# A change to a kernel

A Trainium2 kernel in raw Bass. Each change is traced through the code before it is run; then its result is given, and at the end why.

## The inputs

From the reference program:

~~~python
kernel_name = 'mk_gps_d1_gnn_r8_a39a78'
~~~

The reference program's inputs, by name, type and shape:

~~~text
x: float32 [6250, 256]
src: int32 [100000]
dst: int32 [100000]
L0_gnn_W: float32 [256, 256]
L0_gnn_conv_bias: float32 [256]
L0_gnn_ln_weight: float32 [256]
L0_gnn_ln_bias: float32 [256]
L0_gnn_prelu_a: float32 [1]
L0_mix_t: float32 [4]
L0_mix_w_qkv: float32 [256, 384]
L0_mix_mem_kv: float32 [2, 4, 32, 4]
L0_mix_w_out: float32 [128, 256]
L0_mix_b_out: float32 [256]
L0_mix_g_out: float32 [256]
L0_mix_g_pre: float32 [256]
L0_ffn_gamma: float32 [256]
L0_ffn_beta: float32 [256]
L0_ffn_Wr: float32 [256, 8]
L0_ffn_br: float32 [8]
L0_ffn_W1: float32 [8, 256, 512]
L0_ffn_b1: float32 [8, 512]
L0_ffn_W2: float32 [8, 512, 256]
L0_ffn_b2: float32 [8, 256]
~~~

## The kernel

This version passes the check below. Parts that the changes do not touch are left out, as marked.

~~~python
import concourse.bass as bass
from concourse import mybir
from contextlib import ExitStack
f32, i32, bf16, f16 = mybir.dt.float32, mybir.dt.int32, mybir.dt.bfloat16, mybir.dt.float16
i16 = mybir.dt.int16
ALU, ACT, AX = mybir.AluOpType, mybir.ActivationFunctionType, mybir.AxisListType
P = 128
N, E, D = 6250, 100000, 256
NX, HID, EPS = 8, 512, 1e-5
HEADS, DH, MEM = 4, 32, 4
KC = D // P
HC = HID // P
T = -(-N // P)
TAIL = N - (T - 1) * P
NP = T * P
GC = 4
GE = GC * P
NG = -(-E // GE)
GH = NG // 2
WIN = 96
NC = NG * GC
OHC = 14
AHC = 28
OHB = NC // AHC
# ... lines 25 to 34 stand in the diff
RUNS = [(min(g0 for (g0, _), k in zip(DBLK, DWB) if k == d), max(g1 for (_, g1), k in zip(DBLK, DWB) if k == d), d)
        for d in sorted(set(DWB))]
assert all((d - 1) * -(-WIN // d) < WIN for d in DWB) and list(DWB) == sorted(DWB) and T * DW <= 512
GQ = NG - ND
FIRST = (1 - GQ) % 4
ZR = 6
WC = 2
NWC = -(-T // WC)
ACCW = N + P
assert ACCW >= (N // WIN + 1) * WIN and ND < GH and NG == 2 * GH and NG == 4 * T and NC % (2 * OHC) == 0 and T % 4 == 1
PADNODE = 8191
SW = -(-N // WIN)
NTILE = (2 * N + NX * (P - 1)) // P
NSTEP = NTILE + 1
assert (NTILE - 1) % 4 == 0
IB = 7
NB = 7
assert 2 * T == 2 * NB * IB
UN = 4
U = T // UN
W1ROW = KC * HID + HC
PIECE = 250
NPIECE = N // PIECE
SPAN = 2 * PIECE
NSPAN = -(-N // SPAN)
assert NPIECE * PIECE == N
SLAB = 4 * P
NSLAB = -(-T // 4)
NPAIR = -(-T // 2)
def build(nc, a_x, a_src, a_dst, a_gw, a_cb, a_lnw, a_lnb, a_pre, a_wqkv, a_mk, a_mv, a_wout, a_bout,
          a_gout, a_gpre, a_gamma, a_beta, a_wr, a_br, a_w1, a_w2, a_b2, a_out):
    table = nc.dram_tensor("table", (N, D), f32, kind="Internal").ap()
    outside = nc.dram_tensor("outside", (P, NC), f32, kind="Internal").ap()
    ntable = nc.dram_tensor("ntable", (N, D + 2), f32, kind="Internal").ap()
    dflat = nc.dram_tensor("dflat", (NP,), f32, kind="Internal").ap()
    with ExitStack() as ctx:
        def sb(name, shape, dt=f32):
            return ctx.enter_context(nc.sbuf_tensor(name, shape, dt))
        def semaphore(phase, name):
            phase.append(nc.alloc_semaphore(name))
            return phase[-1]
        def over(phase):
            nc.clear_and_free_semaphores(phase)
            nc.all_engine_barrier()
        R1 = sb("R1", [P, T * D])
        R2 = sb("R2", [P, KC * NP])
        R3 = sb("R3", [P, KC * ACCW])
        RG = sb("RG", [P, 4 * W1ROW])
        x_all = R1[:, 0:T * D].rearrange("p (t f) -> p t f", f=D)
        zT = R2[:, :].rearrange("p (k n) -> p k n", k=KC)
        y_all = x_all
        o_all = x_all
        adj = [R1[:, b * T * P:(b + 1) * T * P].rearrange("p (j n) -> p j n", n=P) for b in range(2)]
        def o_tile(t):
            if t == T - 1 and T % 2 == 1:
                return zT[:, :, t * P:T * P]
            lo = (t - t % 2) * P
            return halved(zT[:, t % 2, lo:lo + D])
        def halved(ap):
            return ap.rearrange("p (k n) -> p k n", k=KC)
        acc = R3[:, :].rearrange("p (k n) -> p k n", k=KC)
        grows = RG[:, 0:16 * D].rearrange("p (s f) -> p s f", f=D)
        dstrel = sb("dstrel", [P, NG + 1, GC])
        dslow = R1[:, T * P:T * P + NC].rearrange("p (g c) -> p g c", c=GC)
        dall = R1[:, 0:N]
        gw = RG[:, 4 * D:6 * D].rearrange("p (k n) -> p k n", k=KC)
        fstats = RG[:, 6 * D:6 * D + KC * NPIECE * 6].rearrange("p (k i s) -> p k i s", k=KC, s=6)
        stats = RG[:, 9 * D:9 * D + 6 * T].rearrange("p (t s) -> p t s", s=6)
        mv = RG[:, 9 * D + 6 * T:9 * D + 8 * T].rearrange("p (t s) -> p t s", s=2)
        srci = sb("srci", [P, NG, GC], i32)
        base_i = sb("base_i", [1, NG], i32)
        off_i = sb("off_i", [1, GC, GH], i32)
        first_i = sb("first_i", [1, GH], i32)
        slo = sb("slo", [P, MD])
        iokey = sb("iokey", [P, T * DW], f16)
        ohk = sb("ohk", [P, 2, T * DW], bf16)
        ohs = sb("ohs", [P, 3, P], bf16)
        zrow = sb("zrow", [P, ZR, D])
        vsl = sb("vsl", [P, 2, P + 1])
        flag_i = sb("flag_i", [1, 1], i32)
        ident = sb("ident", [P, P])
        ones = sb("ones", [P, P])
        tri = sb("tri", [P, P])
        iwin = sb("iwin", [P, P])
        valid = sb("valid", [P, 1])
        wqkv = sb("wqkv", [P, KC, 384])
        gpre = sb("gpre", [P, KC])
        gamma = sb("gamma", [P, KC])
        beta = sb("beta", [P, KC])
        wr = sb("wr", [P, KC, NX])
        wout = sb("wout", [P, D])
        cw = wout
        bout = sb("bout", [P, D])
        gout = sb("gout", [P, D])
        pre = sb("pre", [P, 1])
        cbf, lnwf, lnbf = (RG[:, 16 * D + KC * k:16 * D + KC * (k + 1)] for k in range(3))
        brr = sb("brr", [P, NX])
        mk = sb("mk", [P, MEM])
        mvv = sb("mvv", [P, MEM])
        deg = sb("deg", [P, T])
        dinv = sb("dinv", [P, T])
        rstd = sb("rstd", [P, T])
        zs_s = sb("zs_s", [P, T])
        zs_b = sb("zs_b", [P, T])
        cq = sb("cq", [P, T])
        x1s = sb("x1s", [P, T])
        x1b = sb("x1b", [P, T])
        ssq = sb("ssq", [P, T])
        sa = sb("sa", [P, T])
        sc = sb("sc", [P, T])
        sd = sb("sd", [P, T])
        slot = sb("slot", [P, 4, D])
        slotb = sb("slotb", [P, 2, D])
        ksl = sb("ksl", [P, 2, P])
        esl = sb("esl", [P, 2, P])
        qsl = esl
        qtl = vsl[:, :, 0:P]
        small = sb("small", [P, 64])
        S_t = sb("S_t", [P, 2, GC, WIN])
        idxb = small[:, 56:60].bitcast(i32)
        ps = [ctx.enter_context(nc.psum_tensor(f"ps{i}", [P, 512], f32)) for i in range(8)]
        def window(k):
            return ps[k][:, 0:KC * WIN].rearrange("p (h w) -> p h w", h=KC)
        class Chain:
            def __init__(self, eng, s, start=0):
                self.eng, self.s, self.n = eng, s, start
            def done(self, ins):
                self.n = self.n + 1
                ins.then_inc(self.s, 1)
                self.eng.wait_ge(self.s, self.n)
        zflat = zrow[:, :, :].rearrange("p s f -> p (s f)")
        sflat = slot[:, :, :].rearrange("p s f -> p (s f)")
        dst_ld = zflat[:, 0:1024].bitcast(i32).rearrange("p (h e) -> p h e", h=2)
        dstf = zflat[:, 0:1024].rearrange("p (h e) -> p h e", h=2)
        src_ld = R3[:, 0:1024].bitcast(i32).rearrange("p (h e) -> p h e", h=2)
        srcf = R3[:, 0:1024].rearrange("p (h e) -> p h e", h=2)
        ends = R3[:, 1024:1024 + NC].bitcast(i32)
        hiI = R3[:, 2000:2000 + NC].bitcast(i32)
        loI = R3[:, 3000:3000 + NC].bitcast(i32)
        hiB = R3[:, 4000:4000 + NC // 2].bitcast(bf16)
        loB = R3[:, 4500:4500 + NC // 2].bitcast(bf16)
        relf = R3[:, 11600:12624].rearrange("p (h e) -> p h e", h=2)
        tmpf = sflat[:, 0:1024].rearrange("p (h e) -> p h e", h=2)
        dT = RG[:, 2048:2048 + NC].rearrange("p (g c) -> p g c", c=GC)
        slowT = RG[:, 2848:2848 + NC].rearrange("p (g c) -> p g c", c=GC)
        iox = RG[:, 0:P * AHC // 2].bitcast(bf16).rearrange("p (j c) -> p j c", c=AHC)
        ohlo = [R2[:, 2500 * k:2500 * k + P * AHC // 2].bitcast(bf16).rearrange("p (j c) -> p j c", c=AHC)
                for k in range(OHR)]
        ohhi = [R2[:, 2500 * k + 1800:2500 * k + 1800 + T * AHC // 2].bitcast(bf16).rearrange("p (j c) -> p j c", c=AHC)
                for k in range(OHR)]
        zeroB = slotb[:, 0, 0:P // 2].bitcast(bf16)
# ... lines 186 to 192 stand in the diff
        iokey_i = S_t[:, :, :, :].rearrange("p s c w -> p (s c w)").bitcast(i32)[:, 0:T * DW]
        FULL = GH * GE
        TWICE = 2 * FULL - E
        assert 0 <= TWICE < GE
        ZD, ZA = 3, 2
        ZG = ZD + ZA
        NZG = -(-(T - 1) // ZG)
        def dve_tiles(g):
            return [t for t in range(g * ZG, min(g * ZG + ZG, T)) if t % ZG < ZD]
        def act_tiles(g):
            return [t for t in range(g * ZG, min(g * ZG + ZG, T)) if t % ZG >= ZD]
        def made(tiles, t):
            return sum(len(tiles(g)) for g in range(t // ZG)) + len([u for u in tiles(t // ZG) if u <= t])
        def pair(p):
            return range(2 * p, min(2 * p + 2, T))
        EARLY = 2
        BY_DVE = 17
        later = []
        got = [semaphore(later, f"a_rows{k}") for k in range(16)]
        phase = []
        with nc.Block(no_gpsimd_drain=True) as block:
            pads = semaphore(phase, "p_pads")
            w_end = semaphore(phase, "p_edge_ends_in")
            d_in = semaphore(phase, "p_dst_in")
            e_in = semaphore(phase, "p_src_in")
            x_in = [semaphore(phase, f"p_x_in{k}") for k in range(7)]
            w_in = semaphore(phase, "p_weights_in")
            iw_ok = semaphore(phase, "p_iota")
            id_ok = semaphore(phase, "p_identity")
            blk_in = semaphore(phase, "p_block_masks")
            twice = semaphore(phase, "p_doubles_padded")
            dv = semaphore(phase, "p_dve_order")
            pl = semaphore(phase, "p_pool_order")
            iox_ok = semaphore(phase, "p_wide_iota")
            hi_ok = semaphore(phase, "p_tile_numbers")
            hb_ok = semaphore(phase, "p_tile_numbers_short")
            cast_ok = semaphore(phase, "p_edges_cast")
            tr_ok = semaphore(phase, "p_transposed")
            tr_ev = semaphore(phase, "p_transposed_copied")
            rt_ok = semaphore(phase, "p_offsets_transposed")
            rel_ev = semaphore(phase, "p_offsets_copied")
            least_ok = semaphore(phase, "p_chunk_least")
            first_ok = semaphore(phase, "p_block_first")
            rel_ok = semaphore(phase, "p_offsets_ready")
            col_ok = semaphore(phase, "p_bases_ready")
            bt_ok = semaphore(phase, "p_base_transposed")
            oh_ok = semaphore(phase, "p_onehots_ready")
            oh_free = semaphore(phase, "p_onehots_free")
            deg_ok = semaphore(phase, "p_deg_ready")
            slow_ok = semaphore(phase, "p_outside_ready")
            slow_out = semaphore(phase, "p_outside_stored")
            sum_ok = semaphore(phase, "p_sums")
            p_in = semaphore(phase, "p_product_in")
            p_root = semaphore(phase, "p_product_root")
            aff_ok = semaphore(phase, "p_affine_ready")
            val_ok = semaphore(phase, "p_values_ready")
            root_ok = semaphore(phase, "p_roots_ready")
            inv_ok = semaphore(phase, "p_inverse_roots")
            zd_ok = semaphore(phase, "p_z_by_vector")
            za_ok = semaphore(phase, "p_z_by_scalar")
            tw = semaphore(phase, "p_table_written")
            zt_ps = semaphore(phase, "p_zT_psum")
            zt_ok = semaphore(phase, "p_zT_copied")
            @block.sync
            def _(sp):
                sp.dma_start(ends[:, 0:ECOL], a_dst[0:P * ECOL].rearrange("(p e) -> p e", e=ECOL)).then_inc(w_end, 16)
                sp.wait_ge(pads, 1)
                sp.dma_start(ends[0:E - P * ECOL, ECOL:ECOL + 1],
                             a_dst[P * ECOL:E].rearrange("(p e) -> p e", e=1)).then_inc(w_end, 16)
                for src_, dst_, sem_ in ((a_dst, dst_ld, d_in), (a_src, src_ld, e_in)):
                    for h, at in enumerate((0, E - FULL)):
                        sp.dma_start(dst_[0:GH, h, :], src_[at:at + FULL].rearrange("(p e) -> p e", e=GE)).then_inc(sem_, 16)
                for k in range(7):
                    lo, hi = 7 * k, min(7 * k + 7, T - 1)
                    sp.dma_start(x_all[:, lo:hi, :],
                                 a_x[lo * P:hi * P, :].rearrange("(t p) f -> p t f", p=P)).then_inc(x_in[k], 16)
                sp.wait_ge(pads, 2)
                sp.dma_start(x_all[0:TAIL, T - 1, :], a_x[(T - 1) * P:N, :]).then_inc(x_in[6], 16)
                for d_, s_ in (
                    (wqkv[:, :, :], a_wqkv.rearrange("(k p) n -> p k n", p=P)),
# ... lines 273 to 364 left out
            def _(pool):
# ... lines 366 to 382 left out
                for a, b in DBLK:
# ... lines 384 to 423 left out
            def _(pe):
# ... lines 425 to 478 left out
                for k in range(4):
                    nc.tensor.transpose(ps[6][0:1, k * GH:(k + 1) * GH], cols[0:GH, k:k + 1], ident[0:GH, 0:GH])
                for k in range(GC + 1):
                    last = nc.tensor.transpose(ps[7][0:1, k * GH:(k + 1) * GH], cols[0:GH, 4 + k:5 + k],
# ... lines 483 to 487 left out
            def _(v):
# ... lines 489 to 535 left out
                ch.done(nc.vector.tensor_scalar(val3[:, 2 * T:3 * T], ps[7][:, 0:T], 1.0, None, ALU.add))
                v.sem_inc(val_ok, 1)
                v.wait_ge(p_root, 1)
                ch.done(nc.vector.reciprocal(inv, inv))
                ch.done(nc.vector.tensor_tensor(fix, inv, inv, ALU.mult))
                ch.done(nc.vector.tensor_tensor(fix, fix, prod, ALU.mult))
                ch.done(nc.vector.tensor_scalar(fix, fix, -0.5, 1.5, ALU.mult, ALU.add))
                ch.done(nc.vector.tensor_tensor(inv, inv, fix, ALU.mult))
                ch.done(nc.vector.tensor_tensor(zs_b[:, :], negmean, zs_s[:, :], ALU.mult))
                v.sem_inc(aff_ok, 1)
                for g in range(NZG):
                    for t in dve_tiles(g):
                        nc.vector.tensor_scalar(x_all[:, t, :], x_all[:, t, :], zs_s[:, t:t + 1], zs_b[:, t:t + 1],
                                                ALU.mult, ALU.add).then_inc(zd_ok, 1)
                v.wait_ge(root_ok, 1)
                ch.done(nc.vector.reciprocal(root3, root3))
                v.sem_inc(inv_ok, 1)
                v.wait_ge(first_ok, 1)
                ch.done(nc.vector.tensor_copy(cols[h, 8:9], ps[6][0:GH, 500:501]))
                ch.done(nc.vector.tensor_reduce(cols[h, 0:2], dstf[h, :, :], AX.X, ALU.min))
                ch.done(nc.vector.tensor_scalar(cols[h, 4:8], least[h, :], cols[h, 8:9], None, ALU.subtract))
                ch.done(nc.vector.tensor_scalar(bad[h, :], cols[h, 4:8], 0.0, None, ALU.is_lt))
                ch.done(nc.vector.tensor_scalar(cut[h, :], cols[h, 4:8], float(DLIM), None, ALU.is_gt))
                ch.done(nc.vector.tensor_tensor(bad[h, :], bad[h, :], cut[h, :], ALU.add))
                ch.done(nc.vector.scalar_tensor_tensor(cut[h, :], bad[h, :], -1e5, least[h, :], ALU.mult, ALU.add))
                ch.done(nc.vector.tensor_scalar(cut[h, :], cut[h, :], cols[h, 0:1], isd[h, 0:1], ALU.subtract,
                                                ALU.mult))
                ch.done(nc.vector.tensor_scalar(cut[h, :], cut[h, :], cols[h, 0:1], None, ALU.add))
                nc.vector.tensor_scalar(relf[h, 1, :], dstf[h, 1, :], cols[h, 1:2], None, ALU.subtract)
                for c in range(GC):
                    last = nc.vector.tensor_scalar(relf[h, 0, c * P:(c + 1) * P], dstf[h, 0, c * P:(c + 1) * P],
                                                   cut[h, c:c + 1], None, ALU.subtract)
                ch.done(last)
                v.sem_inc(rel_ok, 1)
                ch.done(nc.vector.tensor_scalar(tmpf[h, :, :], dstf[h, :, :], float(N), None, ALU.is_lt))
                ch.done(nc.vector.tensor_tensor(tmpf[h, :, :], tmpf[h, :, :], relf[h, :, :], ALU.mult))
                ch.done(nc.vector.tensor_reduce(cols[h, 2:4], tmpf[h, :, :], AX.X, ALU.max))
                ch.done(nc.vector.tensor_tensor(cols[h, 2:3], cols[h, 2:3], isd[h, 1:2], ALU.mult))
                v.sem_inc(col_ok, 1)
                v.wait_ge(rel_ev, 2)
                v.wait_ge(tr_ev, 4)
                for g0, g1, d in RUNS:
                    nc.vector.tensor_scalar(slowT[:, g0:g1, :], dstrel[:, g0:g1, :], float(d), -1e6, ALU.is_lt, ALU.mult)
                ch.done(nc.vector.tensor_scalar(slowT[:, ND:NG, :], dstrel[:, ND:NG, :], float(WIN), -1e6, ALU.is_lt,
                                                ALU.mult))
                ch.done(nc.vector.tensor_tensor(slowT, slowT, dT, ALU.add))
                v.sem_inc(slow_ok, 1)
                v.wait_ge(bt_ok, 1)
                ch.done(nc.vector.tensor_copy(base_i[0:1, :], ps[6][0:1, 0:NG]))
                ch.done(nc.vector.tensor_scalar(off_i[0:1, :, :].rearrange("p c g -> p (c g)"), ps[7][0:1, 0:GC * GH], 0.0,
                                                float(DLIM), ALU.max, ALU.min))
                ch.done(nc.vector.tensor_copy(first_i[0:1, :], ps[7][0:1, GC * GH:(GC + 1) * GH]))
                ch.done(nc.vector.tensor_reduce(small[0:1, 0:1], ps[6][0:1, NG:2 * NG], AX.X, ALU.max))
                ch.done(nc.vector.tensor_scalar(flag_i[0:1, :], small[0:1, 0:1], float(WIN), None, ALU.is_ge))
                for p in range(BY_DVE):
                    lo, hi = 2 * p * P, (2 * p + 2) * P
                    v.wait_ge(zt_ok, p + 1)
                    nc.vector.tensor_copy(acc[:, :, lo:hi], zT[:, :, lo:hi])
        over(phase)
        rs = cq
        negM = small[:, 1:2]
        mrow = slotb[:, 0, 0:P]
        emk = small[:, 4:4 + MEM]
        emT = sb("emT", [MEM, P])
        mvT = sb("mvT", [MEM, P + 1])
        cn = slotb[:, 0, P:2 * P]
        cnT = slotb[:, 1, 0:P]
        key = dstrel[:, 0:ND, :].rearrange("p g c -> p (g c)")
        zero16 = slotb[:, 1, P:2 * P].bitcast(bf16)
        spare = slot[:, 2:4, :].rearrange("p s f -> p (s f)")
        hotk = [ohk[:, 0, :], ohk[:, 1, :], spare[:, 0:222].bitcast(bf16)[:, 0:T * DW],
                spare[:, 222:444].bitcast(bf16)[:, 0:T * DW]]
        hots = [ohs[:, 0, :], ohs[:, 1, :], ohs[:, 2, :], spare[:, 444:444 + P // 2].bitcast(bf16)]
        xring = [slot[:, 0, :], slot[:, 1, :], slotb[:, 0, :]]
        XR = len(xring)
        junk = slotb[:, 1, 0:P].bitcast(bf16)
        psK = [ps[2], ps[3]]
        psD = ps[4]
        psA = [ps[5][:, 0:D], ps[6][:, 0:D]]
        psQ, psT, psO = ps[5][:, 0:P], ps[6][:, 0:P], ps[7][:, 0:D]
# ... lines 616 to 625 stand in the diff
            return range(n * (q - lo) // (hi - lo), n * (q - lo + 1) // (hi - lo))
        def quarter(seq, r):
            seq = list(seq)
            return seq[(len(seq) * r + 2) // 4:(len(seq) * (r + 1) + 2) // 4]
        def chunks(q):
            for (g0, g1), lo, hi in zip(DBLK, BUILT, BUILT[1:]):
                for m in share(q, lo, hi, (g1 - g0) * GC):
                    yield g0 * GC + m
        def products(q):
            for b in range(NDB):
                for j in share(q, USED[b], USED[b + 1], T):
                    yield b, j
        def block_rows(b):
            return adj[b % 2][:, T - KC:T, :]
        def block_of(m):
            return next(b for b, (g0, g1) in enumerate(DBLK) if m < g1 * GC)
        phase = later
        with nc.Block(no_gpsimd_drain=True) as block:
            pe_done = semaphore(phase, "a_group_multiplied")
            s_ok = semaphore(phase, "a_onehots")
            acc_ok = semaphore(phase, "a_group_added")
            key_ok = semaphore(phase, "a_chunk_onehots")
            cnt_ps = semaphore(phase, "a_chunk_counted")
            cnt_ok = semaphore(phase, "a_chunk_added")
            clear = semaphore(phase, "a_counts_cleared")
            z_in = [semaphore(phase, f"a_z_rows{k}") for k in range(ZR)]
            z_used = semaphore(phase, "a_z_rows_used")
            blk_cp = semaphore(phase, "a_block_rows_copied")
            blk_t = semaphore(phase, "a_block_turned")
            blk_ok = semaphore(phase, "a_block_added")
            k_ps = semaphore(phase, "a_keys_psum")
            k_max = semaphore(phase, "a_keys_max")
            kv_ps = semaphore(phase, "a_kv_psum")
            v_ok = semaphore(phase, "a_values_copied")
            ks_ok = semaphore(phase, "a_keys_less_max")
            ex_ok = semaphore(phase, "a_keys_exp")
            cx_ok = semaphore(phase, "a_context_added")
            m_ok = semaphore(phase, "a_max_ready")
            mem_ok = semaphore(phase, "a_memory_exp")
            mid_pe = semaphore(phase, "a_setup_products")
            mid_dve = semaphore(phase, "a_setup_vector")
            q_ps = semaphore(phase, "a_q_psum")
            q_top = semaphore(phase, "a_q_max")
            q_sub = semaphore(phase, "a_q_less_max")
            q_exp = semaphore(phase, "a_q_exp")
            q_sum = semaphore(phase, "a_q_sum")
            q_inv = semaphore(phase, "a_q_sum_inverse")
            q_n = semaphore(phase, "a_q_normed")
            qt_ps = semaphore(phase, "a_qT_psum")
            qt_ok = semaphore(phase, "a_qT_copied")
            o_ps = semaphore(phase, "a_o_psum")
            o_ok = semaphore(phase, "a_o_ready")
            sq_ok = semaphore(phase, "a_o_squared")
            xs_in = [semaphore(phase, f"a_x{k}") for k in range(XR)]
            xb_ok = semaphore(phase, "a_x_plus_norm")
            on_ok = semaphore(phase, "a_attention_normed")
            res_ok = semaphore(phase, "a_residual_summed")
            root_in = semaphore(phase, "a_root_in")
            root_ok = semaphore(phase, "a_root_done")
            dv = semaphore(phase, "a_dve_order")
            late = semaphore(phase, "a_late_weights_in")
            dr_ok = semaphore(phase, "a_dinv_rows_copied")
            dr_out = semaphore(phase, "a_dinv_rows_stored")
            da_in = semaphore(phase, "a_dinv_spread")
            @block.sync
            def _(sp):
                def z_rows(b, j):
                    i = b * T + j
                    if i >= ZR:
                        sp.wait_ge(z_used, i - ZR + 1)
                    n = P if j < T - 1 else TAIL
                    sp.dma_start(zrow[0:n, i % ZR, :], table[j * P:j * P + n, :]).then_inc(z_in[i % ZR], 16)
                def x_tile(t):
                    if t >= XR:
                        sp.wait_ge(res_ok, t - XR + 1)
                    if t < T - 1:
                        sp.dma_start(xring[t % XR], a_x[t * P:(t + 1) * P, :]).then_inc(xs_in[t % XR], 16)
                    else:
                        sp.dma_start(xring[t % XR][0:TAIL, :], a_x[t * P:N, :]).then_inc(xs_in[t % XR], 16)
                for q in range(-2, GQ - 2):
                    for b, j in products(q + 2):
                        z_rows(b, j)
                    for t in share(q + 2, D0, D1, T):
                        x_tile(t)
                    if q == B1 + 6:
# ... lines 711 to 713 left out
                sp.wait_ge(blk_t, NDB - 1)
                sp.dma_start(dall, dflat[0:N].unsqueeze(0).to_broadcast([P, N])).then_inc(da_in, 16)
                sp.wait_ge(pe_done, GQ - 2)
# ... lines 717 to 723 left out
            def _(pool):
                for q in range(EARLY, GQ):
# ... lines 726 to 734 left out
            def _(pe):
# ... lines 736 to 748 left out
                def count(m):
# ... lines 750 to 752 left out
                    wide = T * DWB[block_of(m)]
                    nc.tensor.matmul(psK[m % 2][:, 0:wide], hots[m % 4], hotk[m % 4][:, 0:wide], start=True,
                                     stop=True).then_inc(cnt_ps, 1)
                def product(b, j):
                    i = b * T + j
                    pe.wait_ge(z_in[i % ZR], i // ZR * 16 + 16)
                    if j == 0:
                        pe.wait_ge(cnt_ok, DBLK[b][1] * GC)
# ... lines 761 to 763 left out
                    nc.tensor.matmul(psD[:, 0:D], adj[b % 2][0:n, j, :], zrow[0:n, i % ZR, :], start=j == 0,
# ... lines 765 to 807 left out
                def attention(q, r):
# ... lines 809 to 835 left out
                    if q == B1 + 1 and r == 0:
                        pe.wait_ge(qt_ok, T)
                        nc.tensor.transpose(psT[0:T, :], dinv[:, :], ident[:, :]).then_inc(mid_pe, 1)
                    for s in quarter(share(q, B0, B1, T + 3), r):
# ... lines 840 to 845 left out
                for q in range(GQ):
                    if q in USED[1:]:
                        turn_block(USED.index(q) - 1)
# ... lines 849 to 857 left out
            def _(act):
                def wipe(b, j, n):
                    return act.activation(adj[b % 2][:, j:j + n, :], iwin[:, :].unsqueeze(1).to_broadcast([P, n, P]),
# ... lines 861 to 895 left out
                for q in range(GQ):
                    if q in USED[1:] and USED.index(q) - 1 < NDB - 2:
                        b = USED.index(q) - 1
# ... lines 899 to 901 left out
                    for r in range(4):
                        for b, j in quarter(products(q), r):
                            if b < NDB - 2 and j % WC == WC - 1 and j < T - 2:
# ... lines 905 to 914 left out
                        for s in quarter(share(q, B0, B1, T + 3), r):
# ... lines 916 to 921 left out
                        if q == B1 and r == 0:
# ... lines 923 to 925 left out
                        for t in quarter(share(q, D0, D1, T), r):
                            x_plus_norm(t)
            @block.vector
            def _(v):
# ... lines 930 to 945 left out
                def add_block(b, groups):
                    at = nc.vector.value_load(first_i[0:1, DBLK[b][0]:DBLK[b][0] + 1], min_val=0, max_val=N - 1)
# ... lines 948 to 951 left out
                def chunk_onehots(m):
                    if m >= 4:
                        v.wait_ge(cnt_ps, m - 3)
                    wide = T * DWB[block_of(m)]
# ... lines 956 to 958 left out
                def chunk_add(m):
# ... lines 960 to 964 left out
                    if m == DBLK[b][0] * GC:
                        v.wait_ge(clear, b + 1 if b < 2 else 2 + (b - 1) * NWC)
                    wide = DWB[b]
                    win = adj[b % 2][:, :, bass.ds(at, wide)]
# ... lines 969 to 988 left out
                def top(t):
                    return small[:, 8 + 4 * (t % 2):12 + 4 * (t % 2)]
                def tot(t):
                    return small[:, 16 + 4 * (t % 2):20 + 4 * (t % 2)]
# ... lines 993 to 1022 left out
                def attention(q, r):
                    for t in quarter(share(q, A0, A1, T), r):
                        keys_max(t)
                    if q == A1 and r == 2:
# ... lines 1027 to 1029 left out
                        ch.done(nc.vector.tensor_reduce(small[:, 0:1], psC[:, 0:P], AX.X, ALU.max))
                        ch.done(nc.vector.tensor_reduce(small[:, 2:3], mk[:, :], AX.X, ALU.max))
                        ch.done(nc.vector.tensor_tensor(small[:, 0:1], small[:, 0:1], small[:, 2:3], ALU.max))
                        ch.done(nc.vector.tensor_scalar(negM, small[:, 0:1], -1.0, None, ALU.mult))
                        v.sem_inc(m_ok, 1)
                        ch.done(nc.vector.tensor_scalar(cn, ident[:, :], small[:, 0:1], None, ALU.mult))
# ... lines 1036 to 1046 left out
                    if q == C1 and r == 2:
                        v.wait_ge(cx_ok, T)
                        ch.done(nc.vector.reciprocal(small[:, 3:4], psC[:, P:P + 1]))
                        ch.done(nc.vector.tensor_scalar(cn, psC[:, 0:P], small[:, 3:4], float(DH) ** -0.5, ALU.mult,
# ... lines 1051 to 1067 left out
                    for s in quarter(share(q, B0, B1, T + 3), r):
# ... lines 1069 to 1080 left out
                    if q == B1 and r == 0:
# ... lines 1082 to 1084 left out
                    if q == B1 + 1 and r == 0:
# ... lines 1086 to 1092 left out
                    if q == B1 + 1 and r == 2:
                        v.wait_ge(mid_pe, 6)
                        nc.vector.tensor_copy(ksl[0:T, 0, :], psT[0:T, :]).then_inc(dr_ok, 1)
                    for t in quarter(share(q, D0, D1, T), r):
# ... lines 1097 to 1099 left out
                    if q == GQ - 1 and r == 3:
# ... lines 1101 to 1126 left out
                for q in range(GQ):
                    if q in USED[1:]:
                        add_block(blocks, q - 1)
                        blocks += 1
                    for r in range(4):
# ... lines 1132 to 1138 left out
                        if r == 2 and q + 1 < GQ:
                            onehots(q + 1)
                add(GQ - 1, blocks)
        over(phase)
        phase = []
        with nc.Block(no_gpsimd_drain=True) as block:
# ... lines 1145 to 1152 left out
            dcur = small[:, 16:16 + GC]
# ... lines 1154 to 1216 left out
        aw, bw = small[:, 20:22], small[:, 22:24]
        tot2, side = small[:, 24:26], small[:, 26:27]
# ... lines 1219 to 1221 left out
        c0 = small[:, 40:40 + NX]
# ... lines 1223 to 1262 left out
        w1_sb = R1[:, 0:NX * W1ROW].rearrange("p (e f) -> p e f", e=NX)
# ... lines 1264 to 1272 left out
        with nc.Block(no_gpsimd_drain=True) as block:
# ... lines 1274 to 1448 left out
            def _(act):
                act.activation(iox16, iwin[:, :].unsqueeze(2).to_broadcast([P, P, OHC]), ACT.Copy).then_inc(ready, 1)
                act.wait_ge(root_in, 1)
                act.activation(small[:, 30:31], small[:, 31:32], ACT.Sqrt).then_inc(root_ok, 1)
# ... lines 1453 to 1503 left out
            def _(v):
# ... lines 1505 to 1535 left out
                both = small[:, 32:32 + 2 * KC].rearrange("p (k s) -> p k s", s=2)
# ... lines 1537 to 1545 left out
                mu, d1, d2, off = small[:, 36:37], small[:, 37:38], small[:, 38:39], small[:, 50:52]
# ... lines 1547 to 1552 left out
                val, root = small[:, 31:32], small[:, 30:31]
# ... lines 1554 to 1915 left out
~~~

## The check

Each version is built for the chip and then run in the instruction-level simulator with its race detector on. The run must end, and the outputs must be finite and agree with the reference within bounds. A version can fail by a data race, a semaphore race, a deadlock, NaN or inf, wrong values, a read of memory that it has not written, or a refusal by the build. The simulator fills memory that was never written with NaN and refuses most reads of bytes that still belong to an earlier tile.

## Change 1, to the kernel above

~~~diff
--- before.py
+++ after.py
@@ -25,10 +25,10 @@
 OHR = 4
 ECOL = E // P
 assert OHB % OHR == 0 and ECOL < NC and E - ECOL * P <= P
-DBLK = ((0, 27), (27, 38), (38, 46), (46, 53), (53, 59), (59, 65), (65, 70), (70, 75))
+DBLK = ((0, 27), (27, 38), (38, 46), (46, 53), (53, 59), (59, 65), (65, 70), (70, 75), (75, 79))
 ND = DBLK[-1][1]
 NDB = len(DBLK)
-DWB = (5, 5, 6, 7, 8, 8, 8, 9)
+DWB = (5, 5, 6, 7, 8, 8, 8, 9, 9)
 DW = max(DWB)
 DLIM = P - DW
 MD = ND * GC
@@ -186,7 +186,7 @@
         root3, val3, tmp3 = (RG[:, 3660 + 3 * T * k:3660 + 3 * T * (k + 1)] for k in range(3))
         negmean, total_x = sd[:, :], sa[:, :]
         iwin_i = slotb[:, 1, 0:P].bitcast(i32)
-        cols = sb("cols", [P, 16])
+        cols = small[:, 8:17]
         least, cut, bad = (sb(name, [P, GC]) for name in ("least", "cut", "bad"))
         inblk = S_t[:, :, :, :].rearrange("p s c w -> p (s c w)")[:, 500:500 + P]
         isd = sb("isd", [P, 2])
@@ -616,10 +616,10 @@
         psC = ps[7]
         A0, A1 = 0, 12
         C0, C1 = 14, 34
-        B0, B1 = 37, 88
-        D0, D1 = 91, GQ - 2
-        BUILT = (0, 33, 47, 61, 74, 86, 95, 104, 112)
-        USED = (33, 47, 61, 74, 86, 95, 104, 112, GQ - 2)
+        B0, B1 = 37, 86
+        D0, D1 = 89, GQ - 2
+        BUILT = (0, 29, 41, 53, 64, 74, 84, 93, 101, 108)
+        USED = (29, 41, 53, 64, 74, 84, 93, 101, 108, GQ - 2)
         def share(q, lo, hi, n):
             if not lo <= q < hi:
                 return range(0)
~~~

### Trace

1. The hunks, in order.
- `DBLK` gains `(75, 79)` and `DWB` gains a ninth entry, 9. So ND goes 75→79, NDB 8→9, MD 300→316 and GQ 121→117. This touches `slo`, `key`, `RUNS`, the two `adj` halves of R1, `blk_t`, `cnt_ps`, `cnt_ok`, `clear` and `z_in`/`z_used`.
- `cols` stops being its own [P, 16] tensor and becomes `small[:, 8:17]`, nine columns.
- B0, B1 become 37, 86, D0 becomes 89 and D1 follows GQ to 115. `BUILT` and `USED` get ten entries each.

2. Constants. N = 6250 gives T = 49, TAIL = 106, NG = 196, GH = 98, NC = 784. ND = 79 < 98 holds. `T * DW` = 441 ≤ 512. For d = 9, 8 · 11 = 88 < 96; the other widths are as before, and `DWB` stays sorted. FIRST is (1 − 117) % 4 = 0, the value (1 − 121) % 4 also gave. `RUNS` for d = 9 becomes (70, 79), and the next instruction takes `slowT[:, ND:NG, :]` from 79, so the pieces meet. No assert fires.

3. Space. `slo` grows by 16 fp32, 64 bytes per partition; the removed `cols` was 16 fp32, 64 bytes. No other printed tensor changes size (`iokey`, `ohk` depend on DW, still 9). The sum is neutral.

4. Are nine columns enough for `cols`? Printed writes are `cols[h, 8:9]`, `0:2`, `4:8`, `2:4` and `2:3`. The reads by PE are `cols[0:GH, k:k + 1]` for k = 0..3 and `cols[0:GH, 4 + k:5 + k]` for k = 0..4, so the highest is column 8, which is `small` column 16. Every column the transposes read is written by DVE before `v.sem_inc(col_ok, 1)`, and `ch.done` waits on each producer.

5. Does another printed user of `small` hit columns 8..16 while `cols` lives? In this phase the printed one is `tensor_reduce(small[0:1, 0:1], ...)`, column 0. `idxb` is 56:60. `top(t)` uses 8..15 and `tot(t)` 16..23, but in the next block, after `over(phase)` with its `nc.all_engine_barrier()`. Hidden preparation lines could use `small` too; they are not shown. On the printed lines the alias is clean.

6. Schedule lists. `BUILT` (0, 29, ..., 101, 108) has ten entries for nine blocks, and `USED[b]` equals `BUILT[b + 1]` throughout, ending at GQ − 2 = 115. Block b + 2 starts building when the use of b ends, the same relation as before. The first block, 108 chunks, spreads over q = 0..28; block 4 builds at 64..73 and is used at 74..83; block 8 builds at 101..107 and is used at 108..114, seven products per q. The sync loop `range(-2, GQ - 2)` covers products for q = 0..116, so all 441 row loads are issued.

7. The shifted attention stages. B covers T + 3 = 52 steps in 49 values of q, D covers 49 tiles in 26. `q == B1 + 1` is 87, `q == B1 + 6` is 92, D0 = B1 + 3 as before. The turns nearest are at 84 and 93, the same distances from B1 + 1 as 86 and 95 were from 89. No new cycle shows in the printed waits.

8. The number of blocks is now odd; who uses the parity? `adj[b % 2]` puts even blocks in R1 columns 0..6271 and odd blocks in 6272..12543. Block 8, the last, therefore sits in `adj[0]`. With eight blocks the last was block 7, in `adj[1]`.

9. Which code overlays one half at the end? `dall = R1[:, 0:N]` is columns 0..6249, inside `adj[0]`. It is written by sync: `sp.wait_ge(blk_t, NDB - 1)` and then `sp.dma_start(dall, dflat[0:N]...to_broadcast([P, N])).then_inc(da_in, 16)`. With NDB = 8 the wait for 7 meant blocks 0..6 turned, so block 6 had left `adj[0]` and only block 7 in `adj[1]` remained. With NDB = 9 the wait for 8 means blocks 0..7 turned. Block 8 is the one still live, and it is in `adj[0]`, exactly under the DMA.

10. Does another wait on the sync queue happen to hold the DMA until block 8 is done? The last row load is i = 8 · 49 + 48 = 440, which waits for `z_used` ≥ 440 − 6 + 1 = 435. Taking one increment per product, as the name and count suggest, products 435..440 (j = 43..48 of block 8) may still be unread; they read `adj[0][0:n, j, :]`, columns 5504..6271. The last `x_tile` waits for `res_ok` ≥ 48 − 3 + 1 = 46, which belongs to attention tiles and is reached around q = 112 or 113, while block 8 is used until q = 114 and turned at q = 115. The next printed wait, `sp.wait_ge(pe_done, GQ - 2)`, stands after the DMA.

11. The turn as well. `block_rows(b)` is `adj[b % 2][:, T - KC:T, :]`, for block 8 columns 6016..6271 of R1, and `turn_block(8)` comes at q = 115. Those rows are written from the block's sum and read by the turn, while the DMA writes 6016..6249. `blk_t` = 9 would mark that finished, and the wait asks for 8. The bodies of `turn_block` and the copy are left out, but the products alone already conflict.

12. DMA bytes go through ports apart from the engines, and the Trainium skill's architecture overview says the engines run independently and are ordered only by semaphores. Nothing on PE waits for `da_in` in the printed product lines, and the sync wait does not cover block 8, so neither order is enforced.

13. Remaining places: `clear` waits `2 + (b - 1) * NWC` and the wipe condition `b < NDB - 2` scale with NDB: the wipe after block 6 serves block 8, and blocks 7 and 8 need none. `count` and `chunk_onehots` take widths from `block_of(m)`, defined to m = 315. These stay consistent.

14. Forecast: space, asserts and the `cols` alias hold on the printed lines. The spread of `dflat` into `dall` writes `adj[0]` while the ninth block's last products and turn still use it, with no ordering wait. The race detector should report that before any value is compared; wrong values would be the consequence otherwise.

Verdict before the run: it fails with a data race (chance of passing: 4 in 100).

### Result

The version failed with a data race.

~~~text
RaceCondition: Single-core race (core 0)
WRITE(R1) without proper synchronization with prior op READ(R1) which is PE instruction #3047, but this WRITE is only synchronized with PE instructions through #3046. The current op is SDMA packets on HWDGE queue of SP (qSPDynamicHW) engines 0,1,2,3,4,5,6,7,8,9,10,11,12,13,14,15 (#529 on engine 0).
Prior Instruction I-8142 :  PE Matmult wait:S[a_z_rows3]>=1168 out=[dt.float32@ps4_set:[[512, 128], [1, 256]]] in=[dt.float32@zrow_set+768:[[1536, 128], [1, 256]], dt.float32@R1_set+5504:[[12544, 128], [1, 128]]] start_tensor_calc=False stop_tensor_calc=False tile_size=(128, 128) tile_position=(0, 0)  update:S[a_z_rows_used]++1
Current Instruction I-2296 :  SP DMACopy wait:S[a_block_turned]>=8 out=[dt.float32@R1_set:[[12544, 128], [1, 6250]]] in=[dt.float32@dflat_set:[[0, 128], [1, 6250]]] queue=qSPDynamicHW mode=Copy oob_is_err=True cce_op=AluOpType.bypass single_packet=False ant_dge_precooked=True  update:S[a_dinv_spread]+=16
~~~

## Trying a fix

Step 9 found it. The reader, waiting for z_rows3 ≥ 1168, is product 435 at column 5504 (step 10); z_used ≥ 435 covers only products 0..434, hence PE #3046. `DBLK`'s ninth entry set it off. The spread can wait for `blk_t` = NDB; `dslow` makes moving `dall` risky.

~~~diff
--- before.py
+++ after.py
@@ -712,5 +712,5 @@
                         sp.dma_start(dflat.rearrange("(t p) -> t p", p=P), ksl[0:T, 0, :]).then_inc(dr_out, 16)
                 sp.wait_ge(dr_out, 16)
-                sp.wait_ge(blk_t, NDB - 1)
+                sp.wait_ge(blk_t, NDB)
                 sp.dma_start(dall, dflat[0:N].unsqueeze(0).to_broadcast([P, N])).then_inc(da_in, 16)
                 sp.wait_ge(pe_done, GQ - 2)
~~~

The ninth turn follows every product and the block rows' copy, so the write to `dall` comes after the last use of `adj[0]`. No space changes. The row loads and x tiles are issued before this wait, so no cycle is visible; a left-out wait for `late` or `da_in` ahead of that turn could still make one. The `cols` alias and the changed stages also depend on left-out lines, but the run got past preparation. A pass is likely. Chance of passing: 84 in 100.

The patched version passed the check.

The run confirms that `sp.wait_ge(blk_t, NDB)` closes the race and brings neither a deadlock nor a second fault; the patched version was not run on a chip. It cures the fault and gives up the overlap of the `dall` spread with block 8's products and turn. The rest of the change stays. That the turn follows "the block rows' copy", and that `dslow` makes a move risky, are guesses at left-out lines.

## Why change 1 failed

The deciding rule, from the skill's architecture overview, is that the engines run independently and only semaphores order them. Before the change the last block had an odd number and lay outside `dall`, so its half, not the wait, protected it. An even last block takes that away. A chip can lose adjacency counts, giving wrong sums; whether it hits was not run.

The trace in hindsight. The forecast was right. Steps 8 to 10 decided it: block parity, the DMA under `adj[0]`, and the `z_used` bound. Step 10 took one `z_used` increment per product from the name and count; the message's `update:S[a_z_rows_used]++1` bears it out. Step 11's turn of block 8 rested on left-out bodies and was not the reported pair; the patched version waits for that turn too. The `cols` alias and the shifted schedule, checked only on printed lines, stand in the patched version, so the simulator has no objection to them; step 5 itself noted hidden preparation lines.

To carry over. When a change alters the number of blocks that alternate between two buffers, recompute which half the last block occupies, and check every early reuse of one half whose wait leaves that last block unfinished.
